# A change to a kernel

A Trainium2 kernel in Tile for eight cores. Each change is traced through the code before it is run; then its result is given, and at the end why.

## The inputs

From the reference program:

~~~python
kernel_name = 'mk_xattn_ffn_d1_seqx_r2_276421'
~~~

The reference program's inputs, by name, type and shape, before any split over the cores:

~~~text
x: bfloat16 [8, 1024, 512]
ctx_1024: bfloat16 [8, 1024, 512]
L0_xattn_Wq: bfloat16 [512, 512]
L0_xattn_bq: bfloat16 [512]
L0_xattn_Wk: bfloat16 [512, 512]
L0_xattn_bk: bfloat16 [512]
L0_xattn_Wv: bfloat16 [512, 512]
L0_xattn_bv: bfloat16 [512]
L0_xattn_Wo: bfloat16 [512, 512]
L0_xattn_bo: bfloat16 [512]
L0_ffn_expert_sel: bfloat16 [16, 512]
L0_ffn_keys: bfloat16 [16, 512, 128]
L0_ffn_values: bfloat16 [16, 128, 512]
L0_ffn_route_scale: bfloat16 [1]
~~~

## The kernel

This version passes the check below.

~~~python
import contextlib
import math
from concourse import bass, mybir
from concourse.libnrt import (PhysicalAddress, get_dma_mask_from_physical, logical_to_physical_core_id)
BF = mybir.dt.bfloat16
F32 = mybir.dt.float32
ALU = mybir.AluOpType
ACTF = mybir.ActivationFunctionType
ENG = mybir.EngineType
def input_shard_spec():
    return {}
def kernel(tc, ins, outs):
    nc = tc.nc
    out = outs[0]
    NB, NH, HD = 8, 16, 32
    SC = 1.0 / math.sqrt(HD)
    xall = ins["x"].rearrange("r (b p) d -> r p b d", p=128)
    call = ins["ctx_1024"].rearrange("r (b p) d -> r p b d", p=128)
    def xv(lo, hi, r):
        return xall[bass.ds(r, 1), :, lo:hi, :].rearrange("r p b d -> p (r b) d")
    def cv(lo, hi, r):
        return call[bass.ds(r, 1), :, lo:hi, :].rearrange("r p b d -> p (r b) d")
    wv = {n: ins["L0_xattn_W" + n].rearrange("(c p) m -> p c m", p=128) for n in "qkvo"}
    keysv = ins["L0_ffn_keys"].rearrange("e (c p) h -> p e c h", p=128)
    valsv = ins["L0_ffn_values"].rearrange("e p d -> p e d")
    pieces = [(b, 0, 512) for b in range(6)] + [(b, u, 256) for b in (6, 7) for u in (0, 256)]
    NP = len(pieces)
    stage = [nc.dram_tensor(f"stage{k}", [7, 128, w], BF) for k, (_, _, w) in enumerate(pieces)]
    stage.append(nc.dram_tensor("stagef", [7, 128, 1], F32))
    FULL = 128.0 * 128.0
    gdr = [nc.dram_tensor(f"gdr{c}", [16, 256], BF) for c in range(4)]
    with contextlib.ExitStack() as es:
        cst = es.enter_context(tc.sbuf_pool(name="cst", bufs=1))
        wk = es.enter_context(tc.sbuf_pool(name="wk", bufs=2))
        ps = es.enter_context(tc.psum_pool(name="ps", bufs=1))
        def k4(shape, name):
            return wk.tile(shape, BF, name=name, tag="k4", bufs=9)
        XT = cst.tile([128, NB, 512], BF, name="XT")
        xt = [XT[:, i, :] for i in range(NB)]
        xb = [cst.tile([128, 512], F32, name=f"xb{i}") for i in range(NB)]
        ctxt = [k4([128, 4, 512], f"ctx{i}") for i in range(2)]
        W = {n: k4([128, 4, 512], f"W{n}") for n in "kqv"}
        W["o"] = cst.tile([128, 4, 512], BF, name="Wo")
        keys = cst.tile([128, 16, 4, 128], BF, name="keys")
        vals = cst.tile([128, 16, 512], BF, name="vals")
        brow = cst.tile([8, 128], BF, name="brow")
        bo_bc = cst.tile([128, 512], BF, name="bo_bc")
        bv_bc = cst.tile([128, 512], BF, name="bv_bc")
        rs_bf = cst.tile([128, 1], BF, name="rs_bf")
        sel = cst.tile([16, 512], BF, name="sel")
        regions = contextlib.ExitStack()
        regions.enter_context(tc.manual_schedule(engines={ENG.PE, ENG.Activation, ENG.DVE, ENG.Pool, ENG.SP}))
        for arm in tc.SwitchCoreId([ENG.SP], n=128):
            r = arm.logical % 8
            nc.sync.dma_start(out=XT[:, 0:2], in_=xall[r, :, 0:2, :])
            nc.sync.dma_start(out=ctxt[0][:, 0:2], in_=call[r, :, 0:2, :])
        nc.scalar.dma_start(out=brow[4:8, :], in_=ins["L0_xattn_bk"].rearrange("(c p) -> c p", p=128))
        nc.scalar.dma_start(out=brow[0:4, :], in_=ins["L0_xattn_bq"].rearrange("(c p) -> c p", p=128))
        nc.sync.dma_start(out=W["k"][:], in_=wv["k"])
        nc.sync.dma_start(out=W["q"][:], in_=wv["q"])
        pid = nc.sync.partition_id()
        ident = cst.tile([128, 128], BF, name="ident")
        nc.gpsimd.memset(ident[:], 1.0)
        nc.gpsimd.affine_select(out=ident[:], in_=ident[:], pattern=[[-1, 128]], compare_op=ALU.is_equal, fill=0.0, base=0, channel_multiplier=1)
        nhalf = cst.tile([128, 1], F32, name="nhalf")
        nc.gpsimd.memset(nhalf[:], -0.5)
        nc.sync.dma_start(out=XT[:, 2:4], in_=xv(2, 4, pid))
        nc.sync.dma_start(out=ctxt[0][:, 2:4], in_=cv(2, 4, pid))
        nc.sync.dma_start(out=W["v"][:], in_=wv["v"])
        nc.sync.dma_start(out=XT[:, 4:8], in_=xv(4, 8, pid))
        nc.gpsimd.dma_start(out=bv_bc[:], in_=ins["L0_xattn_bv"][:].partition_broadcast(128))
        nc.gpsimd.dma_start(out=bo_bc[:], in_=ins["L0_xattn_bo"][:].partition_broadcast(128))
        nc.gpsimd.dma_start(out=sel[:], in_=ins["L0_ffn_expert_sel"][:, :])
        nc.gpsimd.dma_start(out=rs_bf[:], in_=ins["L0_ffn_route_scale"][:].partition_broadcast(128))
        nc.sync.dma_start(out=W["o"][:], in_=wv["o"])
        nc.sync.dma_start(out=ctxt[1][:], in_=cv(4, 8, pid))
        for q in range(2):
            nc.sync.dma_start(out=keys[:, 8 * q:8 * q + 8], in_=keysv[:, 8 * q:8 * q + 8])
        for q in range(2):
            nc.sync.dma_start(out=vals[:, 8 * q:8 * q + 8], in_=valsv[:, 8 * q:8 * q + 8])
        def fp(shape, dt=F32, name="f"):
            return ps.tile(shape, dt, name=name, tag="F", bufs=3)
        ap_ = fp
        Vt = [cst.tile([128, NH, HD + 1], BF, name=f"V{j}") for j in range(NB)]
        for j in range(NB):
            nc.gpsimd.memset(Vt[j][:, :, HD:HD + 1], 1.0)
        QT = [cst.tile([128, 1024], BF, name=f"QT{m}") for m in range(4)]
        KT = [cst.tile([128, 1024], BF, name=f"KT{m}") for m in range(4)]
        slow = []
        clock = [0]
        def chain(*items):
            t = clock[0]
            for d, fn in items:
                t += d
                slow.append((t, fn))
        poolq = []
        def pooled(d, fn):
            poolq.append((clock[0] + d, fn))
        def P(force=False):
            k = 0
            while k < len(poolq):
                if force or poolq[k][0] <= clock[0]:
                    poolq.pop(k)[1]()
                else:
                    k += 1
        def S(n):
            P()
            k = 0
            while n and k < len(slow):
                if slow[k][0] <= clock[0]:
                    slow.pop(k)[1]()
                    n -= 1
                else:
                    k += 1
        def drain(test):
            while not test():
                clock[0] += 1
                S(1)
        xns = {}
        def ln(key, src):
            st = wk.tile([128, 6], F32, name="st", bufs=6)
            mv = wk.tile([128, 2], F32, name="mv", bufs=6)
            rstd = wk.tile([128, 1], F32, name="rstd", bufs=6)
            def apply():
                xn = wk.tile([128, 512], BF, name="xn", bufs=5)
                nc.vector.tensor_scalar(out=xn[:], in0=src, scalar1=mv[:, 0:1], scalar2=rstd[:], op0=ALU.subtract, op1=ALU.mult)
                xns[key] = xn
            def power():
                nc.gpsimd.tensor_tensor(out=rstd[:], in0=rstd[:], in1=nhalf[:], op=ALU.pow)
            def eps():
                nc.vector.tensor_scalar(out=rstd[:], in0=mv[:, 1:2], scalar1=1e-5, scalar2=None, op0=ALU.add)
                power()
            chain((0, lambda: nc.vector.bn_stats(out=st[:], in_=src)),
                  (1, lambda: nc.vector.bn_aggr(out=mv[:], in_=st[:])),
                  (1, eps),
                  (4, apply))
        def ln_pair(i, d=0):
            st = wk.tile([128, 2, 6], F32, name="st2", bufs=3)
            mv = wk.tile([128, 2, 2], F32, name="mv2", bufs=3)
            rstd = wk.tile([128, 2, 1], F32, name="rstd2", bufs=3)
            def stats(u):
                nc.vector.bn_stats(out=st[:, u, :], in_=xt[i + u])
            def aggr(u):
                nc.vector.bn_aggr(out=mv[:, u, :], in_=st[:, u, :])
            def eps():
                nc.vector.tensor_scalar(out=rstd[:], in0=mv[:, :, 1:2], scalar1=1e-5, scalar2=None, op0=ALU.add)
                nc.gpsimd.tensor_tensor(out=rstd[:], in0=rstd[:], in1=nhalf[:].unsqueeze(1).to_broadcast([128, 2, 1]), op=ALU.pow)
            def apply(u):
                xn = wk.tile([128, 512], BF, name="xn", bufs=5)
                nc.vector.tensor_scalar(out=xn[:], in0=xt[i + u], scalar1=mv[:, u, 0:1], scalar2=rstd[:, u, :], op0=ALU.subtract, op1=ALU.mult)
                xns["x", i + u] = xn
            def fin():
                eps()
                for u in range(2):
                    lazy["x", i + u] = lambda u=u: apply(u)
            def early():
                for u in range(2):
                    if ("x", i + u) in lazy:
                        lazy.pop(("x", i + u))()
            ops = [lambda: stats(0), lambda: stats(1), lambda: aggr(0), lambda: aggr(1), fin]
            if d:
                chain(*((d if k == 0 else 0, o) for k, o in enumerate(ops)), (3, early))
            else:
                for o in ops:
                    o()
                chain((1, early))
        lazy = {}
        def xn_get(key):
            if key[0] == "x":
                drain(lambda: key in lazy or key in xns)
            if key in lazy:
                lazy.pop(key)()
            drain(lambda: key in xns)
            return xns.pop(key)
        def transp4(pt, src):
            for c in range(4):
                nc.tensor.transpose(pt[:, c, :], src[:, 128 * c:128 * c + 128], ident[:])
        bT = cst.tile([128, 8], F32, name="bT")
        def unit_tr(dst, src, eng):
            pt = fp([128, 4, 128], BF, "pt")
            transp4(pt, src)
            if eng == "a":
                return lambda: nc.scalar.copy(out=dst, in_=pt[:])
            return lambda: nc.vector.tensor_copy(out=dst, in_=pt[:])
        def unit_kq(T, w, bcol, src, q, m2, eng):
            p = fp([128, 2, 256])
            for u in range(2):
                m = 2 * m2 + u
                for c in range(4):
                    nc.tensor.matmul(p[:, u, :], W[w][:, c, 128 * m:128 * m + 128], src[:, c, :], start=(c == 0), stop=(c == 3))
            def ev():
                for u in range(2):
                    m = 2 * m2 + u
                    dst = T[m][:, 256 * q:256 * q + 256]
                    if eng == "a":
                        nc.scalar.activation(out=dst, in_=p[:, u, :], func=ACTF.Identity, bias=bT[:, bcol + m:bcol + m + 1])
                    else:
                        nc.vector.tensor_scalar(out=dst, in0=p[:, u, :], scalar1=bT[:, bcol + m:bcol + m + 1], scalar2=None, op0=ALU.add)
            return ev
        def unit_v(j):
            cT, b = cTq[j // 2], j % 2
            p = fp([128, 512])
            for c in range(4):
                nc.tensor.matmul(p[:], cT[:, c, 128 * b:128 * b + 128], W["v"][:, c, :], start=(c == 0), stop=(c == 3))
            return lambda: nc.vector.tensor_tensor(out=Vt[j][:, :, 0:HD], in0=p[:].rearrange("p (h d) -> p h d", d=HD), in1=bv_bc[:].rearrange("p (h d) -> p h d", d=HD), op=ALU.add)
        queue = []
        pend = []
        later = []
        def flush():
            while pend:
                pend.pop(0)()
        def F(n=1):
            for _ in range(n):
                clock[0] += 1
                if queue:
                    fn, dl = queue.pop(0)
                    if dl < 99:
                        flush()
                    ev = fn()
                    ls = list(later)
                    later.clear()
                    flush()
                    for f in ls:
                        f()
                    if ev is not None:
                        pend.append(ev)
                else:
                    flush()
                S(2)
        cTq = {}
        xTq = {}
        def tr_c(i, eng):
            if i % 2 == 0:
                cTq[i // 2] = wk.tile([128, 4, 256], BF, name="cT", bufs=3)
            return unit_tr(cTq[i // 2][:, :, 128 * (i % 2):128 * (i % 2) + 128], ctxt[i // 4][:, i % 4, :], eng)
        def tr_x(i, eng):
            if i % 2 == 0:
                xTq[i // 2] = wk.tile([128, 4, 256], BF, name="xT", bufs=2)
            return unit_tr(xTq[i // 2][:, :, 128 * (i % 2):128 * (i % 2) + 128], xn_get(("x", i)), eng)
        def put(fn, dl=99):
            queue.append((fn, dl))
        zero = cst.tile([128, 512], BF, name="zero")
        nc.vector.memset(zero[:], 0.0)
        dps = ps.tile([128, 8, HD + 1], F32, name="dps", tag="O", bufs=1)
        def warm(n):
            for _ in range(n):
                nc.tensor.matmul(dps[:].rearrange("p a b -> p (a b)"), zero[:, 0:128], zero[:, 0:264], start=True, stop=True)
        warm(16)
        ln_pair(0)
        for i in range(2):
            put(lambda i=i: tr_c(i, "a"))
        F(2)
        warm(9)
        pb = ap_([128, 8], BF, "pb")
        nc.tensor.transpose(pb[:], brow[:], ident[0:8, 0:8])
        flush()
        put(lambda: unit_kq(KT, "k", 4, cTq[0], 0, 0, "a"))
        put(lambda: tr_x(0, "v"))
        put(lambda: unit_kq(KT, "k", 4, cTq[0], 0, 1, "a"))
        put(lambda: (warm(4), tr_x(1, "v"), ln_pair(2))[1])
        nc.scalar.copy(out=bT[:], in_=pb[:])
        F(4)
        flush()
        warm(4)
        put(lambda: unit_kq(QT, "q", 0, xTq[0], 0, 0, "a"))
        F(1)
        flush()
        drain(lambda: not slow)
        selT = cst.tile([128, 4, 16], BF, name="selT")
        rs = cst.tile([128, 1], F32, name="rs")
        def unit_sel():
            psel = fp([128, 4, 16], BF, "psel")
            for c in range(4):
                nc.tensor.transpose(psel[:, c, :], sel[:, 128 * c:128 * c + 128], ident[0:16, 0:16])
            def ev():
                nc.vector.tensor_copy(out=selT[:], in_=psel[:])
                nc.vector.tensor_copy(out=rs[:], in_=rs_bf[:])
            return ev
        def add_xb(i):
            nc.gpsimd.tensor_tensor(out=xb[i][:], in0=xt[i], in1=bo_bc[:], op=ALU.add)
        def TX(i, e="v"):
            put(lambda: tr_x(i, e), 0)
        def TC(i, e="v"):
            put(lambda: tr_c(i, e), 0)
        def Q(q, m):
            put(lambda: unit_kq(QT, "q", 0, xTq[q], q, m, "v"), 0)
        def K(q, m):
            put(lambda: unit_kq(KT, "k", 4, cTq[q], q, m, "a"), 0)
        def V(j):
            put(lambda: unit_v(j), 0)
        put(lambda: unit_kq(QT, "q", 0, xTq[0], 0, 1, "a"), 0)
        TX(2, "a"), TX(3, "a"), V(0), Q(1, 0), V(1), Q(1, 1)
        TC(2), TC(3), K(1, 0), K(1, 1), V(2), TX(4)
        TX(5), Q(2, 0), Q(2, 1), TC(4), TC(5), put(unit_sel, 0), V(3)
        K(2, 0), K(2, 1), TX(6), TX(7), V(4)
        Q(3, 0), Q(3, 1), TC(6), TC(7), V(5)
        K(3, 0), K(3, 1), V(6), V(7)
        PT = {}
        def scores(j, g):
            if not 0 <= j < NB:
                return
            lo = 128 if j == 0 else 0
            hi = 256 if j == NB - 1 else 384
            q0 = 128 * (j - 1)
            s = ps.tile([128, 4, 512], F32, name="s", tag="S", bufs=1)
            for i in range(4):
                nc.tensor.matmul(s[:, i, lo:hi], KT[g][32 * i:32 * i + 32, 128 * j:128 * j + 128],
                                 QT[g][32 * i:32 * i + 32, q0 + lo:q0 + hi], start=True, stop=True,
                                 tile_position=(32 * i, 0))
            pt = wk.tile([128, 4, 384], BF, name="PT", bufs=15)
            nc.scalar.activation(out=pt[:, :, lo:hi], in_=s[:, :, lo:hi], func=ACTF.Exp, scale=SC)
            def masks():
                if j > 0:
                    nc.gpsimd.affine_select(out=pt[:, :, 0:128], in_=pt[:, :, 0:128], pattern=[[0, 4], [1, 128]], compare_op=ALU.is_ge, fill=0.0, base=0, channel_multiplier=-1)
                if j < NB - 1:
                    nc.gpsimd.affine_select(out=pt[:, :, 256:384], in_=pt[:, :, 256:384], pattern=[[0, 4], [-1, 128]], compare_op=ALU.is_ge, fill=0.0, base=0, channel_multiplier=1)
            pooled(2, masks)
            PT[j, g] = pt
        st = {}
        rcall = cst.tile([128, NB, NH], F32, name="rcall")
        def ok(b):
            return 0 <= b < NB
        def pv(b, h2):
            js = [j for j in (b - 1, b, b + 1) if ok(j)]
            o = ps.tile([128, 8, HD + 1], F32, name="o", tag="O", bufs=1)
            for k in range(8):
                h = 8 * h2 + k
                for j in js:
                    sl = 128 * (b - j + 1)
                    nc.tensor.matmul(o[:, k, :], PT[j, h // 4][:, h % 4, sl:sl + 128], Vt[j][:, h, :], start=(j == js[0]), stop=(j == js[-1]))
            st["o"] = o
        def norm(b, h2):
            o = st["o"]
            if h2 == 0:
                st["ao"] = wk.tile([128, 512], BF, name="ao", bufs=2)
            rc = rcall[:, b, 8 * h2:8 * h2 + 8].unsqueeze(2)
            nc.vector.reciprocal(out=rc, in_=o[:, :, HD:HD + 1])
            nc.vector.tensor_tensor(out=st["ao"][:, 256 * h2:256 * h2 + 256].rearrange("p (h d) -> p h d", d=HD), in0=o[:, :, 0:HD], in1=rc.to_broadcast([128, 8, HD]), op=ALU.mult)
        x2T = {}
        gT = {}
        gbc = {}
        lsd = {}
        def router(a, lg):
            c, u = divmod(a, 2)
            if u == 0:
                lsd[c] = wk.tile([128, 2, 16], F32, name="ls", bufs=2)
            ls = lsd[c]
            nc.vector.tensor_copy(out=ls[:, u, :], in_=lg[:])
            if u == 0:
                return
            ex = wk.tile([128, 2, 16], F32, name="ex", bufs=2)
            m8 = wk.tile([128, 2, 8], F32, name="m8", bufs=2)
            sg = wk.tile([128, 2, 16], F32, name="sg", bufs=2)
            gs = wk.tile([128, 2, 16], F32, name="gs", bufs=2)
            sm = wk.tile([128, 2, 1], F32, name="sm", bufs=2)
            gb = wk.tile([128, 2, 16], BF, name="gb", bufs=2)
            hold = {}
            def vmax(v):
                nc.vector.max(out=m8[:, v, :], in_=ls[:, v, :])
            def pick(v):
                nc.vector.scalar_tensor_tensor(out=gs[:, v, :], in0=ls[:, v, :], scalar=m8[:, v, 3:4], in1=sg[:, v, :], op0=ALU.is_ge, op1=ALU.mult, accum_out=sm[:, v, :])
            def gate(v):
                nc.vector.tensor_scalar(out=gb[:, v, :], in0=gs[:, v, :], scalar1=sm[:, v, :], scalar2=rs[:], op0=ALU.mult, op1=ALU.mult)
            def tr():
                pg = hold["pg"] = ap_([16, 2, 128], BF, "pg")
                for v in range(2):
                    nc.tensor.transpose(pg[:, v, :], gb[:, v, :], ident[:])
            def fin():
                nc.vector.tensor_copy(out=gT[c][:], in_=hold["pg"][:].rearrange("p a b -> p (a b)"))
                nc.sync.dma_start(out=gdr[c][:], in_=gT[c][:])
                gbc[c] = []
                for q in range(2):
                    t = k4([128, 8, 256], "gbc")
                    nc.sync.dma_start(out=t[:], in_=gdr[c][8 * q:8 * q + 8, :].partition_broadcast(128))
                    gbc[c].append(t)
                queue_ffn(c)
            nc.scalar.activation(out=ex[:], in_=ls[:], func=ACTF.Exp, scale=-1.0)
            chain((0, lambda: vmax(0)), (0, lambda: vmax(1)),
                  (0, lambda: nc.vector.tensor_scalar(out=ex[:], in0=ex[:], scalar1=1.0, scalar2=None, op0=ALU.add)),
                  (1, lambda: nc.vector.reciprocal(out=sg[:], in_=ex[:])),
                  (0, lambda: pick(0)), (0, lambda: pick(1)),
                  (1, lambda: nc.vector.tensor_scalar(out=sm[:], in0=sm[:], scalar1=1e-9, scalar2=None, op0=ALU.max)),
                  (0, lambda: nc.vector.reciprocal(out=sm[:], in_=sm[:])),
                  (0, lambda: gate(0)), (0, lambda: gate(1)),
                  (1, tr), (1, fin))
        cc = regions.enter_context(tc.collective(replica_groups=[list(range(8))], shared_outs=[s[:] for s in stage], sems=NP + 1))
        XL = cst.tile([128, 4, 256], BF, name="XL")
        flag = cst.tile([128, 1], F32, name="flag")
        frow = cst.tile([1, 8], F32, name="frow")
        nc.vector.memset(frow[:], FULL)
        ones = cst.tile([128, 128], BF, name="ones")
        nc.vector.memset(ones[:], 1.0)
        def src(c):
            return flag[:] if c == NP else xt[c] if c < 6 else XL[:, c - 6, :]
        def unit_flag():
            lo = wk.tile([128, NB, NH], F32, name="lo", bufs=1)
            cnt = wk.tile([128, 1], F32, name="cnt", bufs=1)
            cb = wk.tile([128, 1], BF, name="cb", bufs=1)
            nc.vector.tensor_scalar(out=lo[:], in0=rcall[:], scalar1=1e-30, scalar2=None, op0=ALU.is_ge)
            nc.vector.scalar_tensor_tensor(out=lo[:], in0=rcall[:], scalar=1e30, in1=lo[:], op0=ALU.is_le, op1=ALU.mult, accum_out=cnt[:])
            nc.vector.tensor_copy(out=cb[:], in_=cnt[:])
            def tr():
                pf = fp([128, 1], F32, "pf")
                nc.tensor.matmul(pf[:], ones[:], cb[:], start=True, stop=True)
                def ev():
                    nc.vector.tensor_copy(out=flag[:], in_=pf[:])
                    later.append(lambda: send(NP))
                    stores.append(NP)
                return ev
            queue.insert(min(3, len(queue)), (tr, 99))
        def send(c):
            for arm in tc.SwitchCoreId([ENG.Pool], n=128):
                lg = arm.logical
                r = lg % 8
                dst = logical_to_physical_core_id(lg - r, arm.node_id_4, trn_type="TRN2")
                me = arm.pa.phys
                if r != 0:
                    mask = get_dma_mask_from_physical(me, dst)
                    pa = PhysicalAddress.from_phys(dst)
                    cc.remote_dma(stage[c][r - 1], src(c), remote_sem=cc.sems[c], pid=pa.pnc, routing_id=pa.rid, dma_engine_mask=mask)
                else:
                    cc.wait_entry_barrier(synchronizes=[stage[c][:]])
                    n = sum(bin(get_dma_mask_from_physical(logical_to_physical_core_id(lg + q, arm.node_id_4, trn_type="TRN2"), me)).count("1") for q in range(1, 8))
                    cc.wait_inc(cc.sems[c], n, acquire=[stage[c][:]])
        def store(cs):
            with tc.If(pid == 0):
                for c in cs:
                    if c == NP:
                        nc.sync.dma_start(out=frow[0:1, 0:1], in_=flag[0:1, :])
                        nc.sync.dma_start(out=frow[0:1, 1:8], in_=stage[NP][:, 0:1, :].rearrange("q o z -> (o z) q"), allow_slow_non_contiguous=True)
                        continue
                    i, c0, w = pieces[c]
                    nc.sync.dma_start(out=out[0, 128 * i:128 * i + 128, c0:c0 + w], in_=src(c))
                    nc.sync.dma_start(out=out[1:8, 128 * i:128 * i + 128, c0:c0 + w], in_=stage[c][:])
        stores = []
        sent = {}
        def flush_stores(s):
            ready = [c for c in stores if sent.setdefault(c, s) < s]
            if ready:
                store(ready)
                for c in ready:
                    stores.remove(c)
        def queue_ffn(c):
            hT = [None, None]
            def f1(k):
                if k % 4 == 0:
                    hT[k // 4] = k4([128, 8, 256], "hT")
                p = fp([128, 2, 256])
                for u in range(2):
                    for cc_ in range(4):
                        nc.tensor.matmul(p[:, u, :], keys[:, 2 * k + u, cc_, :], x2T[c][:, cc_, :], start=(cc_ == 0), stop=(cc_ == 3))
                kk = 2 * (k % 4)
                h = hT[k // 4]
                g = gbc[c][k // 4]
                return lambda: nc.vector.scalar_tensor_tensor(out=h[:, kk:kk + 2, :], in0=p[:], scalar=0.0, in1=g[:, kk:kk + 2, :], op0=ALU.max, op1=ALU.mult)
            hold = {}
            def f2(b, k):
                i = 2 * c + b
                if k == 0:
                    hold[b] = fp([128, 512])
                p = hold[b]
                for e in range(4 * k, 4 * k + 4):
                    nc.tensor.matmul(p[:], hT[e // 8][:, e % 8, 128 * b:128 * b + 128], vals[:, e, :], start=(e == 0), stop=(e == 15))
                if k < 3:
                    return None
                def ev():
                    nc.vector.tensor_tensor(out=xt[i], in0=p[:], in1=xb[i][:], op=ALU.add)
                    later.append(lambda: send(i))
                    stores.append(i)
                return ev
            def f2h(b, u, k):
                cs = slice(256 * u, 256 * u + 256)
                n = 6 + 2 * b + u
                if k == 0:
                    hold["h", b, u] = fp([128, 256])
                p = hold["h", b, u]
                for e in range(8 * k, 8 * k + 8):
                    nc.tensor.matmul(p[:], hT[e // 8][:, e % 8, 128 * b:128 * b + 128], vals[:, e, cs], start=(e == 0), stop=(e == 15))
                if k < 1:
                    return None
                def ev():
                    nc.vector.tensor_tensor(out=XL[:, n - 6, :], in0=p[:], in1=xb[6 + b][:, cs], op=ALU.add)
                    later.append(lambda: send(n))
                    stores.append(n)
                return ev
            for k in range(8):
                put(lambda k=k: f1(k))
            for b in range(2):
                if c == 3:
                    for u in range(2):
                        for k in range(2):
                            put(lambda b=b, u=u, k=k: f2h(b, u, k))
                    continue
                for k in range(4):
                    put(lambda b=b, k=k: f2(b, k))
        def slot(s, T):
            b = s - 2
            a = s - 3
            flush()
            P(True)
            done = [0]
            def FF():
                n = T[done[0]]
                done[0] += 1
                if n:
                    F(n)
                elif s < 2:
                    clock[0] += 1
                    flush()
                    S(2)
                    d = fp([128, 512], F32, "d")
                    for _ in range(2):
                        nc.tensor.matmul(d[:], zero[:, 0:128], zero[:], start=True, stop=True)
                else:
                    clock[0] += 1
                    flush()
                    S(2)
            scores(s, 0)
            if ok(b):
                pv(b, 0)
            FF()
            if ok(b):
                norm(b, 0)
            if s < 1:
                ln_pair(4, 2)
                ln_pair(6, 18)
            scores(s, 1)
            if ok(b):
                pv(b, 1)
            FF()
            if ok(b):
                norm(b, 1)
            if ok(a):
                c = a // 2
                if a % 2 == 0:
                    x2T[c] = wk.tile([128, 4, 256], BF, name="x2T", bufs=2)
                    gT[c] = wk.tile([16, 256], BF, name="gT", bufs=2)
            scores(s, 2)
            FF()
            if ok(b):
                pt = ap_([128, 4, 128], BF, "pt")
                transp4(pt, st["ao"])
            FF()
            if ok(b):
                aoT = wk.tile([128, 4, 128], BF, name="aoT", bufs=2)
                nc.vector.tensor_copy(out=aoT[:], in_=pt[:])
            FF()
            if ok(b):
                p = ap_([128, 512])
                for cc_ in range(4):
                    nc.tensor.matmul(p[:], aoT[:, cc_, :], W["o"][:, cc_, :], start=(cc_ == 0), stop=(cc_ == 3))
            FF()
            scores(s, 3)
            if ok(b):
                nc.vector.tensor_tensor(out=xb[b][:], in0=p[:], in1=xb[b][:], op=ALU.add)
                ln(("y", b), xb[b][:])
            if ok(a):
                xn = xn_get(("y", a))
                pt = ap_([128, 4, 128], BF, "pt")
                transp4(pt, xn)
            FF()
            if ok(a):
                nc.vector.tensor_copy(out=x2T[c][:, :, 128 * (a % 2):128 * (a % 2) + 128], in_=pt[:])
                lg = ap_([128, 16], F32, "lg")
                for cc_ in range(4):
                    nc.tensor.matmul(lg[:], x2T[c][:, cc_, 128 * (a % 2):128 * (a % 2) + 128], selT[:, cc_, :], start=(cc_ == 0), stop=(cc_ == 3))
            FF()
            if ok(a):
                router(a, lg)
        pooled(9, lambda: add_xb(0))
        E = (1, 1, 0, 1, 1, 0, 1, 0)
        G = (2, 1, 1, 0, 1, 1, 1, 1)
        for s, T in enumerate([(2, 2, 2, 0, 0, 0, 1, 0), (2, 1, 1, 0, 0, 0, 1, 1), (2, 1, 0, 1, 1, 1, 1, 0), E, E,
                               (1, 1, 0, 0, 1, 0, 0, 0), (1, 1, 1, 0, 1, 1, 1, 1), (1, 1, 1, 0, 1, 1, 1, 1), G, G, G]):
            slot(s, T)
            if s == 9:
                unit_flag()
            if s == 10:
                for _ in range(3):
                    F(1)
            if s < 7:
                pooled(4, lambda s=s: add_xb(s + 1))
            flush_stores(s)
        drain(lambda: not slow)
        P(True)
        k = 0
        while queue:
            F(1)
            k += 1
            flush_stores(100 + k // 2)
        flush()
        for f in later:
            f()
        for c in list(stores):
            store([c])
        def tr_to(dst, src):
            pt = fp([128, 4, 128], BF, "pt")
            transp4(pt, src)
            nc.vector.tensor_copy(out=dst, in_=pt[:])
        def norm_rows(src):
            s6 = wk.tile([128, 6], F32, name="st", bufs=6)
            mv = wk.tile([128, 2], F32, name="mv", bufs=6)
            rstd = wk.tile([128, 1], F32, name="rstd", bufs=6)
            xn = wk.tile([128, 512], BF, name="xn", bufs=5)
            nc.vector.bn_stats(out=s6[:], in_=src)
            nc.vector.bn_aggr(out=mv[:], in_=s6[:])
            nc.vector.tensor_scalar(out=rstd[:], in0=mv[:, 1:2], scalar1=1e-5, scalar2=None, op0=ALU.add)
            nc.gpsimd.tensor_tensor(out=rstd[:], in0=rstd[:], in1=nhalf[:], op=ALU.pow)
            nc.vector.tensor_scalar(out=xn[:], in0=src, scalar1=mv[:, 0:1], scalar2=rstd[:], op0=ALU.subtract, op1=ALU.mult)
            return xn
        def exact_batch(r):
            nc.sync.dma_start(out=XT[:], in_=xv(0, NB, r))
            ct = [k4([128, 4, 512], "ct") for _ in range(2)]
            for u in range(2):
                nc.sync.dma_start(out=ct[u][:], in_=cv(4 * u, 4 * u + 4, r))
            for i in range(NB):
                blk = slice(128 * i, 128 * i + 128)
                for kind in range(2):
                    T = wk.tile([128, 4, 128], BF, name="aoT", bufs=2)
                    tr_to(T[:], norm_rows(xt[i]) if kind else ct[i // 4][:, i % 4, :])
                    p = fp([128, 4, 128])
                    for m in range(4):
                        for c in range(4):
                            nc.tensor.matmul(p[:, m, :], W["q" if kind else "k"][:, c, 128 * m:128 * m + 128], T[:, c, :], start=(c == 0), stop=(c == 3))
                    for m in range(4):
                        bc = m + (0 if kind else 4)
                        nc.vector.tensor_scalar(out=(QT if kind else KT)[m][:, blk], in0=p[:, m, :], scalar1=bT[:, bc:bc + 1], scalar2=None, op0=ALU.add)
                    if not kind:
                        p = fp([128, 512])
                        for c in range(4):
                            nc.tensor.matmul(p[:], T[:, c, :], W["v"][:, c, :], start=(c == 0), stop=(c == 3))
                        nc.vector.tensor_tensor(out=Vt[i][:, :, 0:HD], in0=p[:].rearrange("p (h d) -> p h d", d=HD), in1=bv_bc[:].rearrange("p (h d) -> p h d", d=HD), op=ALU.add)
                add_xb(i)
            for i in range(NB):
                exact_block(r, i)
        def exact_block(r, i):
            js = [j for j in (i - 1, i, i + 1) if ok(j)]
            nk = 128 * len(js)
            k0 = 128 * js[0]
            ao = wk.tile([128, 512], BF, name="ao", bufs=2)
            for h in range(NH):
                g, u = divmod(h, 4)
                rows = slice(32 * u, 32 * u + 32)
                p = fp([128, 384])
                nc.tensor.matmul(p[:, 0:nk], QT[g][rows, 128 * i:128 * i + 128], KT[g][rows, k0:k0 + nk], start=True, stop=True, tile_position=(32 * u, 0))
                sc = wk.tile([128, 384], F32, name="sc", tag="k4", bufs=9)
                nc.vector.tensor_scalar(out=sc[:, 0:nk], in0=p[:, 0:nk], scalar1=SC, scalar2=None, op0=ALU.mult)
                if i > 0:
                    nc.gpsimd.affine_select(out=sc[:, 0:128], in_=sc[:, 0:128], pattern=[[1, 128]], compare_op=ALU.is_ge, fill=-1e9, base=0, channel_multiplier=-1)
                if i < NB - 1:
                    nc.gpsimd.affine_select(out=sc[:, nk - 128:nk], in_=sc[:, nk - 128:nk], pattern=[[-1, 128]], compare_op=ALU.is_ge, fill=-1e9, base=0, channel_multiplier=1)
                mx = wk.tile([128, 1], F32, name="mx", bufs=2)
                nc.vector.tensor_reduce(out=mx[:], in_=sc[:, 0:nk], axis=mybir.AxisListType.X, op=ALU.max)
                nc.vector.tensor_scalar(out=mx[:], in0=mx[:], scalar1=-1.0, scalar2=None, op0=ALU.mult)
                pb_ = wk.tile([128, 4, 128], BF, name="eP", tag="k4", bufs=9)
                sm_ = wk.tile([128, 1], F32, name="es", bufs=2)
                nc.scalar.activation(out=pb_[:].rearrange("p a b -> p (a b)")[:, 0:nk], in_=sc[:, 0:nk], func=ACTF.Exp, bias=mx[:], accum_out=sm_[:])
                pt = fp([128, 4, 128], BF, "pt")
                for k in range(len(js)):
                    nc.tensor.transpose(pt[:, k, :], pb_[:, k, :], ident[:])
                pT = wk.tile([128, 4, 128], BF, name="ePT", tag="k4", bufs=9)
                nc.vector.tensor_copy(out=pT[:, 0:len(js), :], in_=pt[:, 0:len(js), :])
                o = fp([128, HD])
                for k, j in enumerate(js):
                    nc.tensor.matmul(o[:], pT[:, k, :], Vt[j][:, h, 0:HD], start=(k == 0), stop=(k == len(js) - 1))
                rc = wk.tile([128, 1], F32, name="er", bufs=2)
                nc.vector.reciprocal(out=rc[:], in_=sm_[:])
                nc.vector.tensor_scalar(out=ao[:, 32 * h:32 * h + 32], in0=o[:], scalar1=rc[:], scalar2=None, op0=ALU.mult)
            aoT = wk.tile([128, 4, 128], BF, name="aoT", bufs=2)
            tr_to(aoT[:], ao)
            p = fp([128, 512])
            for c in range(4):
                nc.tensor.matmul(p[:], aoT[:, c, :], W["o"][:, c, :], start=(c == 0), stop=(c == 3))
            nc.vector.tensor_tensor(out=xb[i][:], in0=p[:], in1=xb[i][:], op=ALU.add)
            yT = wk.tile([128, 4, 128], BF, name="aoT", bufs=2)
            tr_to(yT[:], norm_rows(xb[i][:]))
            lg = fp([128, 16], F32, "lg")
            for c in range(4):
                nc.tensor.matmul(lg[:], yT[:, c, :], selT[:, c, :], start=(c == 0), stop=(c == 3))
            ls = wk.tile([128, 16], F32, name="els", bufs=1)
            ex = wk.tile([128, 16], F32, name="eex", bufs=1)
            m8 = wk.tile([128, 8], F32, name="em8", bufs=1)
            gs = wk.tile([128, 16], F32, name="egs", bufs=1)
            sm = wk.tile([128, 1], F32, name="esm", bufs=1)
            nc.vector.tensor_copy(out=ls[:], in_=lg[:])
            nc.vector.max(out=m8[:], in_=ls[:])
            nc.scalar.activation(out=ex[:], in_=ls[:], func=ACTF.Exp, scale=-1.0)
            nc.vector.tensor_scalar(out=ex[:], in0=ex[:], scalar1=1.0, scalar2=None, op0=ALU.add)
            nc.vector.reciprocal(out=ex[:], in_=ex[:])
            nc.vector.scalar_tensor_tensor(out=gs[:], in0=ls[:], scalar=m8[:, 3:4], in1=ex[:], op0=ALU.is_ge, op1=ALU.mult, accum_out=sm[:])
            nc.vector.tensor_scalar(out=sm[:], in0=sm[:], scalar1=1e-9, scalar2=None, op0=ALU.max)
            nc.vector.reciprocal(out=sm[:], in_=sm[:])
            nc.vector.tensor_scalar(out=gs[:], in0=gs[:], scalar1=sm[:], scalar2=rs[:], op0=ALU.mult, op1=ALU.mult)
            acc = ps.tile([128, 4, 512], F32, name="acc", tag="S", bufs=1)
            for g in range(4):
                p = fp([128, 4, 128])
                for u in range(4):
                    for c in range(4):
                        nc.tensor.matmul(p[:, u, :], yT[:, c, :], keys[:, 4 * g + u, c, :], start=(c == 0), stop=(c == 3))
                hg = wk.tile([128, 4, 128], BF, name="hg", tag="k4", bufs=9)
                for u in range(4):
                    nc.vector.tensor_scalar(out=hg[:, u, :], in0=p[:, u, :], scalar1=0.0, scalar2=gs[:, 4 * g + u:4 * g + u + 1], op0=ALU.max, op1=ALU.mult)
                hT = wk.tile([128, 4, 128], BF, name="hTe", tag="k4", bufs=9)
                tr_to(hT[:], hg[:].rearrange("p a b -> p (a b)"))
                for u in range(4):
                    e = 4 * g + u
                    nc.tensor.matmul(acc[:, 0, :], hT[:, u, :], vals[:, e, :], start=(e == 0), stop=(e == 15))
            oe = wk.tile([128, 512], BF, name="ao", bufs=2)
            nc.vector.tensor_tensor(out=oe[:], in0=acc[:, 0, :], in1=xb[i][:], op=ALU.add)
            nc.sync.dma_start(out=out[bass.ds(r, 1), 128 * i:128 * i + 128, :].rearrange("r p d -> p (r d)"), in_=oe[:])
        low = cst.tile([1, 1], F32, name="low")
        badi = cst.tile([1, 1], mybir.dt.int32, name="badi")
        nc.vector.tensor_reduce(out=low[:], in_=frow[:], axis=mybir.AxisListType.X, op=ALU.min)
        nc.vector.tensor_scalar(out=badi[:], in0=low[:], scalar1=FULL - 0.5, scalar2=None, op0=ALU.is_lt)
        regions.close()
        bad = nc.values_load(badi[0:1, 0:1], min_val=0, max_val=1)
        with tc.If(bad > 0):
            for n in "kqv":
                W[n] = k4([128, 4, 512], "W" + n)
                nc.sync.dma_start(out=W[n][:], in_=wv[n])
            with tc.For_i(0, NB) as r:
                exact_batch(r)
~~~

## The check

Each version is built for the chip and then run in the instruction-level simulator with its race detector on. The run must end, and the outputs must be finite and agree with the reference within bounds. A version can fail by a data race, a semaphore race, a deadlock, NaN or inf, wrong values, a read of memory that it has not written, or a refusal by the build. The simulator fills memory that was never written with NaN and refuses most reads of bytes that still belong to an earlier tile. Tile gives a tile its slot at its first write; tiles of one tag take their slots in the order in which the code first writes them, while other ready work may be reordered; a deadlock over slots is found when the kernel is built. The race detector takes semaphore waits and drains, with what follows from them, as order. Queue order serves between TensorE's matmuls and transposes, except in the row-tile case below; on another engine it does not order a compute instruction's write after an earlier compute instruction's read, whatever the distance. It also counts as data races, when nothing orders them, two engines on one PSUM bank and 32-partition quadrant, reads included; two matmuls from different row tiles of one tiling mode into one bank and quadrant; and two Pool instructions in which different Q7 cores both read or both write the same 16 partitions, the cores being counted from each operand's start partition. A wait on an engine's compute instruction covers its earlier compute instructions. Most reads of SBUF or PSUM bytes last written under another tensor's name are refused, padding included.

## Change 1, to the kernel above

~~~diff
--- before.py
+++ after.py
@@ -23,7 +23,7 @@
     wv = {n: ins["L0_xattn_W" + n].rearrange("(c p) m -> p c m", p=128) for n in "qkvo"}
     keysv = ins["L0_ffn_keys"].rearrange("e (c p) h -> p e c h", p=128)
     valsv = ins["L0_ffn_values"].rearrange("e p d -> p e d")
-    pieces = [(b, 0, 512) for b in range(6)] + [(b, u, 256) for b in (6, 7) for u in (0, 256)]
+    pieces = [(b, 0, 512) for b in range(6)] + [(6, 0, 256), (6, 256, 256), (7, 0, 256), (7, 256, 128), (7, 384, 128)]
     NP = len(pieces)
     stage = [nc.dram_tensor(f"stage{k}", [7, 128, w], BF) for k, (_, _, w) in enumerate(pieces)]
     stage.append(nc.dram_tensor("stagef", [7, 128, 1], F32))
@@ -56,8 +56,9 @@
             nc.sync.dma_start(out=ctxt[0][:, 0:2], in_=call[r, :, 0:2, :])
         nc.scalar.dma_start(out=brow[4:8, :], in_=ins["L0_xattn_bk"].rearrange("(c p) -> c p", p=128))
         nc.scalar.dma_start(out=brow[0:4, :], in_=ins["L0_xattn_bq"].rearrange("(c p) -> c p", p=128))
-        nc.sync.dma_start(out=W["k"][:], in_=wv["k"])
-        nc.sync.dma_start(out=W["q"][:], in_=wv["q"])
+        for u in range(2):
+            for n in "kq":
+                nc.sync.dma_start(out=W[n][:, :, 256 * u:256 * u + 256], in_=wv[n][:, :, 256 * u:256 * u + 256])
         pid = nc.sync.partition_id()
         ident = cst.tile([128, 128], BF, name="ident")
         nc.gpsimd.memset(ident[:], 1.0)
@@ -67,11 +68,11 @@
         nc.sync.dma_start(out=XT[:, 2:4], in_=xv(2, 4, pid))
         nc.sync.dma_start(out=ctxt[0][:, 2:4], in_=cv(2, 4, pid))
         nc.sync.dma_start(out=W["v"][:], in_=wv["v"])
+        nc.sync.dma_start(out=bv_bc[:], in_=ins["L0_xattn_bv"][:].partition_broadcast(128))
         nc.sync.dma_start(out=XT[:, 4:8], in_=xv(4, 8, pid))
-        nc.gpsimd.dma_start(out=bv_bc[:], in_=ins["L0_xattn_bv"][:].partition_broadcast(128))
-        nc.gpsimd.dma_start(out=bo_bc[:], in_=ins["L0_xattn_bo"][:].partition_broadcast(128))
-        nc.gpsimd.dma_start(out=sel[:], in_=ins["L0_ffn_expert_sel"][:, :])
-        nc.gpsimd.dma_start(out=rs_bf[:], in_=ins["L0_ffn_route_scale"][:].partition_broadcast(128))
+        nc.sync.dma_start(out=bo_bc[:], in_=ins["L0_xattn_bo"][:].partition_broadcast(128))
+        nc.sync.dma_start(out=sel[:], in_=ins["L0_ffn_expert_sel"][:, :])
+        nc.sync.dma_start(out=rs_bf[:], in_=ins["L0_ffn_route_scale"][:].partition_broadcast(128))
         nc.sync.dma_start(out=W["o"][:], in_=wv["o"])
         nc.sync.dma_start(out=ctxt[1][:], in_=cv(4, 8, pid))
         for q in range(2):
@@ -132,8 +133,8 @@
                 power()
             chain((0, lambda: nc.vector.bn_stats(out=st[:], in_=src)),
                   (1, lambda: nc.vector.bn_aggr(out=mv[:], in_=st[:])),
-                  (1, eps),
-                  (4, apply))
+                  (0, eps),
+                  (2, apply))
         def ln_pair(i, d=0):
             st = wk.tile([128, 2, 6], F32, name="st2", bufs=3)
             mv = wk.tile([128, 2, 2], F32, name="mv2", bufs=3)
@@ -245,27 +246,41 @@
         def warm(n):
             for _ in range(n):
                 nc.tensor.matmul(dps[:].rearrange("p a b -> p (a b)"), zero[:, 0:128], zero[:, 0:264], start=True, stop=True)
-        warm(16)
-        ln_pair(0)
+        warm(14)
+        lnf = []
+        for i in range(2):
+            st0 = wk.tile([128, 6], F32, name="st", bufs=6)
+            mv0 = wk.tile([128, 2], F32, name="mv", bufs=6)
+            rstd0 = wk.tile([128, 1], F32, name="rstd", bufs=6)
+            nc.vector.bn_stats(out=st0[:], in_=xt[i])
+            nc.vector.bn_aggr(out=mv0[:], in_=st0[:])
+            nc.vector.tensor_scalar(out=rstd0[:], in0=mv0[:, 1:2], scalar1=1e-5, scalar2=None, op0=ALU.add)
+            nc.gpsimd.tensor_tensor(out=rstd0[:], in0=rstd0[:], in1=nhalf[:], op=ALU.pow)
+            lnf.append((mv0, rstd0))
         for i in range(2):
             put(lambda i=i: tr_c(i, "a"))
         F(2)
-        warm(9)
+        for i in range(2):
+            xn = wk.tile([128, 512], BF, name="xn", bufs=5)
+            nc.vector.tensor_scalar(out=xn[:], in0=xt[i], scalar1=lnf[i][0][:, 0:1], scalar2=lnf[i][1][:], op0=ALU.subtract, op1=ALU.mult)
+            xns["x", i] = xn
+            if i == 0:
+                e0 = tr_x(0, "v")
+                e0()
         pb = ap_([128, 8], BF, "pb")
         nc.tensor.transpose(pb[:], brow[:], ident[0:8, 0:8])
         flush()
+        nc.scalar.copy(out=bT[:], in_=pb[:])
         put(lambda: unit_kq(KT, "k", 4, cTq[0], 0, 0, "a"))
-        put(lambda: tr_x(0, "v"))
-        put(lambda: unit_kq(KT, "k", 4, cTq[0], 0, 1, "a"))
-        put(lambda: (warm(4), tr_x(1, "v"), ln_pair(2))[1])
-        nc.scalar.copy(out=bT[:], in_=pb[:])
-        F(4)
+        F(1)
+        put(lambda: tr_x(1, "v"))
+        F(1)
         flush()
-        warm(4)
+        warm(3)
         put(lambda: unit_kq(QT, "q", 0, xTq[0], 0, 0, "a"))
         F(1)
         flush()
-        drain(lambda: not slow)
+        ln_pair(2)
         selT = cst.tile([128, 4, 16], BF, name="selT")
         rs = cst.tile([128, 1], F32, name="rs")
         def unit_sel():
@@ -288,13 +303,12 @@
             put(lambda: unit_kq(KT, "k", 4, cTq[q], q, m, "a"), 0)
         def V(j):
             put(lambda: unit_v(j), 0)
-        put(lambda: unit_kq(QT, "q", 0, xTq[0], 0, 1, "a"), 0)
-        TX(2, "a"), TX(3, "a"), V(0), Q(1, 0), V(1), Q(1, 1)
-        TC(2), TC(3), K(1, 0), K(1, 1), V(2), TX(4)
-        TX(5), Q(2, 0), Q(2, 1), TC(4), TC(5), put(unit_sel, 0), V(3)
-        K(2, 0), K(2, 1), TX(6), TX(7), V(4)
-        Q(3, 0), Q(3, 1), TC(6), TC(7), V(5)
-        K(3, 0), K(3, 1), V(6), V(7)
+        K(0, 1), put(lambda: unit_kq(QT, "q", 0, xTq[0], 0, 1, "v"), 0), TC(2), TC(3)
+        TX(2), TX(3), Q(1, 0), Q(1, 1), V(0), K(1, 0), V(1), K(1, 1)
+        TX(4), TX(5), V(2), Q(2, 0), Q(2, 1), TC(4)
+        TC(5), V(3), K(2, 0), K(2, 1), put(unit_sel, 0)
+        TX(6), TX(7), V(4), Q(3, 0), Q(3, 1)
+        TC(6), TC(7), V(5), K(3, 0), K(3, 1), V(6), V(7)
         PT = {}
         def scores(j, g):
             if not 0 <= j < NB:
@@ -341,6 +355,7 @@
         gbc = {}
         lsd = {}
         def router(a, lg):
+            print('SLOT router',a,clock[0],[t for t,_ in slow])
             c, u = divmod(a, 2)
             if u == 0:
                 lsd[c] = wk.tile([128, 2, 16], F32, name="ls", bufs=2)
@@ -373,6 +388,7 @@
                     t = k4([128, 8, 256], "gbc")
                     nc.sync.dma_start(out=t[:], in_=gdr[c][8 * q:8 * q + 8, :].partition_broadcast(128))
                     gbc[c].append(t)
+                print('PUSH',c,len(queue))
                 queue_ffn(c)
             nc.scalar.activation(out=ex[:], in_=ls[:], func=ACTF.Exp, scale=-1.0)
             chain((0, lambda: vmax(0)), (0, lambda: vmax(1)),
@@ -384,14 +400,17 @@
                   (0, lambda: gate(0)), (0, lambda: gate(1)),
                   (1, tr), (1, fin))
         cc = regions.enter_context(tc.collective(replica_groups=[list(range(8))], shared_outs=[s[:] for s in stage], sems=NP + 1))
-        XL = cst.tile([128, 4, 256], BF, name="XL")
+        XL = cst.tile([128, 2, 512], BF, name="XL")
         flag = cst.tile([128, 1], F32, name="flag")
         frow = cst.tile([1, 8], F32, name="frow")
         nc.vector.memset(frow[:], FULL)
         ones = cst.tile([128, 128], BF, name="ones")
         nc.vector.memset(ones[:], 1.0)
         def src(c):
-            return flag[:] if c == NP else xt[c] if c < 6 else XL[:, c - 6, :]
+            if c == NP:
+                return flag[:]
+            i, c0, w = pieces[c]
+            return xt[c] if c < 6 else XL[:, i - 6, c0:c0 + w]
         def unit_flag():
             lo = wk.tile([128, NB, NH], F32, name="lo", bufs=1)
             cnt = wk.tile([128, 1], F32, name="cnt", bufs=1)
@@ -468,18 +487,18 @@
                     later.append(lambda: send(i))
                     stores.append(i)
                 return ev
-            def f2h(b, u, k):
-                cs = slice(256 * u, 256 * u + 256)
-                n = 6 + 2 * b + u
+            def f2h(n, k, nk):
+                i, c0, w = pieces[n]
+                b = i - 6
                 if k == 0:
-                    hold["h", b, u] = fp([128, 256])
-                p = hold["h", b, u]
-                for e in range(8 * k, 8 * k + 8):
-                    nc.tensor.matmul(p[:], hT[e // 8][:, e % 8, 128 * b:128 * b + 128], vals[:, e, cs], start=(e == 0), stop=(e == 15))
-                if k < 1:
+                    hold["h", n] = fp([128, 256])
+                p = hold["h", n]
+                for e in range(16 // nk * k, 16 // nk * (k + 1)):
+                    nc.tensor.matmul(p[:, 0:w], hT[e // 8][:, e % 8, 128 * b:128 * b + 128], vals[:, e, c0:c0 + w], start=(e == 0), stop=(e == 15))
+                if k < nk - 1:
                     return None
                 def ev():
-                    nc.vector.tensor_tensor(out=XL[:, n - 6, :], in0=p[:], in1=xb[6 + b][:, cs], op=ALU.add)
+                    nc.vector.tensor_tensor(out=XL[:, b, c0:c0 + w], in0=p[:, 0:w], in1=xb[i][:, c0:c0 + w], op=ALU.add)
                     later.append(lambda: send(n))
                     stores.append(n)
                 return ev
@@ -487,9 +506,11 @@
                 put(lambda k=k: f1(k))
             for b in range(2):
                 if c == 3:
-                    for u in range(2):
-                        for k in range(2):
-                            put(lambda b=b, u=u, k=k: f2h(b, u, k))
+                    for n in range(6, NP):
+                        nk = pieces[n][2] // 128
+                        if pieces[n][0] == 6 + b:
+                            for k in range(nk):
+                                put(lambda n=n, k=k, nk=nk: f2h(n, k, nk))
                     continue
                 for k in range(4):
                     put(lambda b=b, k=k: f2(b, k))
@@ -530,54 +551,50 @@
             FF()
             if ok(b):
                 norm(b, 1)
+            scores(s, 2)
             if ok(a):
                 c = a // 2
                 if a % 2 == 0:
-                    x2T[c] = wk.tile([128, 4, 256], BF, name="x2T", bufs=2)
+                    x2T[c] = wk.tile([128, 4, 256], BF, name="x2T", bufs=3)
                     gT[c] = wk.tile([16, 256], BF, name="gT", bufs=2)
-            scores(s, 2)
-            FF()
+                xn = xn_get(("y", a))
+                py = ap_([128, 4, 128], BF, "pt")
+                transp4(py, xn)
             if ok(b):
                 pt = ap_([128, 4, 128], BF, "pt")
                 transp4(pt, st["ao"])
+            if ok(a):
+                nc.vector.tensor_copy(out=x2T[c][:, :, 128 * (a % 2):128 * (a % 2) + 128], in_=py[:])
             FF()
             if ok(b):
                 aoT = wk.tile([128, 4, 128], BF, name="aoT", bufs=2)
                 nc.vector.tensor_copy(out=aoT[:], in_=pt[:])
             FF()
+            scores(s, 3)
             if ok(b):
                 p = ap_([128, 512])
                 for cc_ in range(4):
                     nc.tensor.matmul(p[:], aoT[:, cc_, :], W["o"][:, cc_, :], start=(cc_ == 0), stop=(cc_ == 3))
+            if ok(a):
+                lg = ap_([128, 16], F32, "lg")
+                for cc_ in range(4):
+                    nc.tensor.matmul(lg[:], x2T[c][:, cc_, 128 * (a % 2):128 * (a % 2) + 128], selT[:, cc_, :], start=(cc_ == 0), stop=(cc_ == 3))
             FF()
-            scores(s, 3)
             if ok(b):
                 nc.vector.tensor_tensor(out=xb[b][:], in0=p[:], in1=xb[b][:], op=ALU.add)
                 ln(("y", b), xb[b][:])
             if ok(a):
-                xn = xn_get(("y", a))
-                pt = ap_([128, 4, 128], BF, "pt")
-                transp4(pt, xn)
+                router(a, lg)
             FF()
-            if ok(a):
-                nc.vector.tensor_copy(out=x2T[c][:, :, 128 * (a % 2):128 * (a % 2) + 128], in_=pt[:])
-                lg = ap_([128, 16], F32, "lg")
-                for cc_ in range(4):
-                    nc.tensor.matmul(lg[:], x2T[c][:, cc_, 128 * (a % 2):128 * (a % 2) + 128], selT[:, cc_, :], start=(cc_ == 0), stop=(cc_ == 3))
-            FF()
-            if ok(a):
-                router(a, lg)
         pooled(9, lambda: add_xb(0))
-        E = (1, 1, 0, 1, 1, 0, 1, 0)
-        G = (2, 1, 1, 0, 1, 1, 1, 1)
-        for s, T in enumerate([(2, 2, 2, 0, 0, 0, 1, 0), (2, 1, 1, 0, 0, 0, 1, 1), (2, 1, 0, 1, 1, 1, 1, 0), E, E,
-                               (1, 1, 0, 0, 1, 0, 0, 0), (1, 1, 1, 0, 1, 1, 1, 1), (1, 1, 1, 0, 1, 1, 1, 1), G, G, G]):
+        G = (2, 1, 1, 1, 2, 1)
+        A = (1, 1, 1, 1, 1, 1)
+        E = (1, 1, 1, 0, 1, 1)
+        for s, T in enumerate([A, A, A, E, E, E, A, G, G, G, G, G]):
+            print('SLOT',s,len(queue),clock[0],len(slow))
             slot(s, T)
             if s == 9:
                 unit_flag()
-            if s == 10:
-                for _ in range(3):
-                    F(1)
             if s < 7:
                 pooled(4, lambda s=s: add_xb(s + 1))
             flush_stores(s)
~~~

### Trace

1. Hunks, in order.
- `pieces`: piece (7,256) splits in two. NP goes from 10 to 11, so there are 12 stage tensors and 12 semaphores.
- W["k"] and W["q"] load in column halves.
- Four constant loads move from the Pool queue to the SP queue.
- `ln` delays shrink to (0,1,0,2).
- The prologue normalises blocks 0 and 1 inline, using tags st, mv, rstd, xn, F, cT and xT.
- K(0,1) moves into the queue ahead of Q(0,1), and the queue is reordered.
- Three prints are added.
- XL becomes [128,2,512], and `src` and `f2h` index by piece.
- `slot` now has six FF calls. The y transpose moves next to the ao transpose, `lg` next to the projection, and x2T gets bufs=3.
- T becomes 12 tuples of six, and the three extra F(1) go.

2. Weight halves: u=0 and 1 cover columns 0:512 of both tensors, so every byte is written. `unit_kq(...,0,0)` reads columns 0:256, and m2=1 reads 256:512. The source runs are 512 B. Closed.

3. Moved loads: bv_bc, bo_bc, sel and rs_bf stay bf16 to bf16, so no cast is asked of SP. `partition_broadcast` is a source with repeats, which the Trainium skill's DMA page allows. Tile orders the readers. Closed.

4. Prologue order. `lnf` holds (mv0, rstd0). bn_stats, bn_aggr, the add and the Pool pow precede the apply, and `nhalf` is set earlier. Tag st has 6 buffers and two are taken. F(2) runs tr_c(0), then tr_c(1). With dl=99, the first F appends ev0; the second runs its fn and then flushes ev0. Pending is then ev1, one F tile.
`e0 = tr_x(0,"v")`: xn_get finds ("x",0) in xns, as the first drain tests `key in lazy or key in xns`. That allocates xTq[0] and a second F tile, and e0 evicts it at once. pb is a third tile. `flush()` evicts ev1, and the copy to bT evicts pb. At most three tiles are live. Closed.

5. bT before use: the copy is issued before the first kq eviction. The first F(1) runs kq K(0,0); cTq[0] is complete after ev1. Its eviction waits in pend; the next F(1) runs tr_x(1), then flushes K and appends the x eviction; `flush()` empties it. Q(0,0) then reads a complete xTq[0]. Closed.

6. ln_pair(2) has no d: five direct ops and chain((1, early)). It fills lazy for blocks 2 and 3. Nothing is left in `slow` from earlier. The queue has K(0,1), Q(0,1), TC2, TC3, TX2, TX3 and so on. xT has two buffers: xTq[1] is written at TX2, after Q(0,1) is the last reader of xTq[0] apart from xTq[0] itself. xTq[2] (TX4) follows Q(0,1), and xTq[3] (TX6) follows Q(1,1). cT has three buffers: cTq[3] (TC6) needs cTq[0]'s last read, V(1), which is earlier. Closed.

7. Queue needs by slot. The list has 4+8+6+5+5+7 = 35 units; print 'SLOT' runs only at trace time. Numbering: K01=1, Q01=2, TC2,TC3=3,4, TX2,TX3=5,6, Q10,Q11=7,8, V0=9, K10=10, V1=11, K11=12, TX4,TX5=13,14, V2=15, Q20,Q21=16,17, TC4=18, TC5=19, V3=20, K20,K21=21,22, sel=23, TX6,TX7=24,25, V4=26, Q30,Q31=27,28, TC6,TC7=29,30, V5=31, K30,K31=32,33, V6,V7=34,35.
Slot 0 with A does six units. `scores(0,0)` reads KT[0] 0:128 and QT[0] 0:256: both were evicted. scores(0,1) comes after one FF: same m2=0 data. scores(0,2) comes after two FFs and needs K01 and Q01.

8. Is Q01 evicted before scores(0,2)? The second FF runs F(1): Q01 has dl=0, so K01's eviction is flushed first, then Q01's matmuls, and `pend.append(ev)` leaves its eviction pending. No flush lies between that and `scores(s, 2)` in `slot`: after FF come `norm` (off), then `scores(s, 2)` directly. scores(0,2) reads `QT[2][..., 0:256]`, whose eviction comes only in the third FF. In the order traced, the read precedes the first write.

9. Does an earlier unit shift this? Before slot 0 the queue is emptied: the two prologue tr_c units ran in F(2), K(0,0) and tr_x(1) in their F(1) calls, and Q(0,0) in its own. So queue[0] is K(0,1) when `slot(0, A)` begins with `flush()`. FF one takes T[0]=1: K(0,1). FF two takes T[1]=1: Q(0,1). The count stands. In the passing code T[0]=2 consumed Q(0,1) first and the next units flushed it.

10. Could QT[2] have been written elsewhere? `unit_kq(QT,"q",0,xTq[0],0,0)` writes m=0,1 only; m2=1 writes m=2,3 at columns 0:256. No memset touches QT. For KT[2], K01's eviction was flushed inside the second FF before Q01's matmuls, so it is written. For QT[2], `scores(0,2)` has i=0..3 with q0=-128, lo=128, hi=384, hence columns 0:256, all unwritten when the matmul is traced. Tile derives dependencies from trace order, so no edge makes the matmul wait for the later eviction; the later write is instead ordered after the read.

11. Remaining places. Piece indexing: pieces 6..10 give XL widths 256,256,256,128,128; `src(9)` is XL[:,1,256:384], matching stage9 [7,128,128]. nk is 2,2,2,1,1, and 16//nk covers all 16 experts. `hold["h", n]` is [128,256] and only 0:w is read. Flag column: `frow[0:1,1:8]` unchanged. Closed.

12. F slots in slot ≥3: py, pt and one pending or held tile make three, and a router `pg` still live beside an f2 hold tile could make four. That depends on the clock in late slots, after slot 0, so it does not change which fault is met first.

13. Later scores: slot 1's scores(1,0) reads QT[0] 0:384, thus Q10 (unit 7). After slot 0 six units are done; slot 1 begins with flush, and scores(1,0) precedes its first FF, which runs unit 7. So Q(1,0) is not even issued, and QT[0] columns 256:384 are likewise unwritten. KT[0] 128:256 is written by K(0,0). This is a second and wider instance of the same fault.

14. Weighing. Certain on every schedule: scores(0,2) reads QT[2] columns 0:256 before any write, and scores(1,0) reads QT[0] 256:384 before any write. QT is a `cst` tile that a later eviction writes, so the read meets memory never written (or, for a tile whose slot comes at its first write, other columns of it). For QT[2] no write at all precedes the read. The possible slot shortage of step 12 ranks below. The forecast is a read of unwritten memory; a build that refuses a tile read before its first write would be the alternative shape of the same fault.

Verdict before the run: it reads memory that it has not written, or goes out of bounds (chance of passing: 4 in 100).

### Result

The version deadlocked.

~~~text
concourse.bass_interp.DeadlockException: Deadlock detected!
Tile pg_1792 (needed by I-1793, InstMatmult from kernel.py::382) is waiting for a slot of tag 'F' of pool 'ps' (bufs=3); all of that tag's slots are held by f_1755, f_1771, lg_1776.
If the tiles on a line above must be live at the same time, raise bufs= for their tag or give some of them another tag.
Core 0, ins I-1794, InstMatmult from kernel.py::382 deadlocked waiting for instruction I-1793, InstMatmult from kernel.py::382 to start in instruction I-1794
Core 0, ins I-1795, InstTensorCopy from kernel.py::384 deadlocked waiting for instruction I-1793, InstMatmult from kernel.py::382 to complete in instruction I-1795
Core 0, ins I-1795, InstTensorCopy from kernel.py::384 deadlocked waiting for instruction I-1794, InstMatmult from kernel.py::382 to complete in instruction I-1795
Core 0, ins I-1796, InstDMACopy from kernel.py::385 deadlocked waiting for instruction I-1795, InstTensorCopy from kernel.py::384 to complete in instruction I-1796
Core 0, ins I-1798, InstDMACopy from kernel.py::389 deadlocked waiting for instruction I-1796, InstDMACopy from kernel.py::385 to complete in instruction I-1798
Core 0, ins I-1800, InstDMACopy from kernel.py::389 deadlocked waiting for instruction I-1796, InstDMACopy from kernel.py::385 to complete in instruction I-1800
Core 0, ins I-1800, InstDMACopy from kernel.py::389 deadlocked waiting for instruction I-1798, InstDMACopy from kernel.py::389 to start in instruction I-1800
Core 0, ins I-1801, InstTensorTensor from kernel.py::584 deadlocked waiting for instruction I-1795, InstTensorCopy from kernel.py::384 to start in instruction I-1801
Core 0, ins I-1806, InstTensorCopy from kernel.py::363 deadlocked waiting for instruction I-1801, InstTensorTensor from kernel.py::584 to start in instruction I-1806
Core 0, ins I-1807, InstMatmult from kernel.py::482 deadlocked waiting for instruction I
~~~

## Trying a fix

All three slots of F are held when I-1793, the first `pg` transpose, needs one: f_1771 is the projection `p`, read by I-1801 (line 584); lg_1776 is read by I-1806 (line 363); f_1755 is likely an `f2` tile. The message is cut after I-1807. The change put `p` and `lg` before one `FF()`, whose `S(2)` can trace `tr` and `fin`; I-1801 then queues behind `fin`'s copy I-1795. A repair must free `lg` before that `FF()`; the one tried here also does not carry `pg` into a later allocation. PSUM has no fourth F bank. Steps 8 and 13 hold too: `QT` is read before its evictions. Likewise, slot 3 traces `lg` before `unit_sel` writes `selT`. Seven units in slot 0 and an earlier `unit_sel` cure both.

~~~diff
--- before.py
+++ after.py
@@ -307,5 +307,5 @@
         TX(2), TX(3), Q(1, 0), Q(1, 1), V(0), K(1, 0), V(1), K(1, 1)
         TX(4), TX(5), V(2), Q(2, 0), Q(2, 1), TC(4)
-        TC(5), V(3), K(2, 0), K(2, 1), put(unit_sel, 0)
+        TC(5), V(3), put(unit_sel, 0), K(2, 0), K(2, 1)
         TX(6), TX(7), V(4), Q(3, 0), Q(3, 1)
         TC(6), TC(7), V(5), K(3, 0), K(3, 1), V(6), V(7)
@@ -355,11 +355,12 @@
         gbc = {}
         lsd = {}
-        def router(a, lg):
-            print('SLOT router',a,clock[0],[t for t,_ in slow])
+        def take_lg(a, lg):
             c, u = divmod(a, 2)
             if u == 0:
                 lsd[c] = wk.tile([128, 2, 16], F32, name="ls", bufs=2)
+            nc.vector.tensor_copy(out=lsd[c][:, u, :], in_=lg[:])
+        def router(a):
+            c, u = divmod(a, 2)
             ls = lsd[c]
-            nc.vector.tensor_copy(out=ls[:, u, :], in_=lg[:])
             if u == 0:
                 return
@@ -399,5 +400,5 @@
                   (0, lambda: nc.vector.reciprocal(out=sm[:], in_=sm[:])),
                   (0, lambda: gate(0)), (0, lambda: gate(1)),
-                  (1, tr), (1, fin))
+                  (1, lambda: (tr(), fin())))
         cc = regions.enter_context(tc.collective(replica_groups=[list(range(8))], shared_outs=[s[:] for s in stage], sems=NP + 1))
         XL = cst.tile([128, 2, 512], BF, name="XL")
@@ -580,4 +581,5 @@
                 for cc_ in range(4):
                     nc.tensor.matmul(lg[:], x2T[c][:, cc_, 128 * (a % 2):128 * (a % 2) + 128], selT[:, cc_, :], start=(cc_ == 0), stop=(cc_ == 3))
+                take_lg(a, lg)
             FF()
             if ok(b):
@@ -585,5 +587,5 @@
                 ln(("y", b), xb[b][:])
             if ok(a):
-                router(a, lg)
+                router(a)
             FF()
         pooled(9, lambda: add_xb(0))
@@ -591,5 +593,5 @@
         A = (1, 1, 1, 1, 1, 1)
         E = (1, 1, 1, 0, 1, 1)
-        for s, T in enumerate([A, A, A, E, E, E, A, G, G, G, G, G]):
+        for s, T in enumerate([(2, 1, 1, 1, 1, 1), A, A, E, E, E, A, G, G, G, G, G]):
             print('SLOT',s,len(queue),clock[0],len(slow))
             slot(s, T)
~~~

At the crowded `FF()` only `p`, one unit tile and a short-lived `pg` remain, three in all; `pg` is copied out before anything else allocates. K(0,1) and Q(0,1) are evicted before `scores(0, 2)`, Q(1,0) before slot 1, Q(1,1) before `scores(1, 2)`, and `selT` before the first `lg`. The shifted counts still meet every later score and value read. Remaining risks are the twelve semaphores, the space for the third `x2T`, and a slot cycle in another tag. Chance of passing: 77 in 100.

The patched version passed the check.

The run confirms the patch as a whole; it was not run on a chip. It cures the slot cycle and the early reads, but no hunk was tested alone. "A repair must free `lg`" is too strong: holding `tr` back would also do. Q(1,0) is evicted by slot 1's opening `flush()`, not "before slot 1". DVE now waits for `lg`, and then for `pg`, without unit work between. Two `print` calls remain to be removed.

## Why change 1 failed

The deciding rule is the message's: every slot of a tag is held, and no holder can be released before the waiting tile's first write. `manual_schedule` fixes the order that closes the cycle. The third holder is an accumulator that `f2` keeps in `hold`: its number puts it before `p`, and `F` flushes every eviction left by an earlier unit before `S(2)`. Before the change, `p` was evicted before `lg` was made, so only one slot-body tile crossed an `FF()`.

On a chip. The build stops while the instructions are being ordered, so no program exists and nothing reaches a chip.

The trace in hindsight. Step 12 went wrong. It closed with "That depends on the clock in late slots, after slot 0, so it does not change which fault is met first". A deadlock over slots is found while the kernel is built, so its slot number is no measure against a read found in simulation. Step 12 counted `py` with `pt`, but never `p` with `lg`. Listing live F tiles at the `FF()` after `lg`, plus the `tr` that `S(2)` may run, gives four against three. Step 14 ranked the faults wrongly for the same reason.

The reads in steps 8 and 13 do stand in the printed code, and the trace missed three more. `scores(1, 1)` and `scores(1, 2)` read `QT` while the evictions of Q(1,0) and Q(1,1) are still pending. In slot 3 `lg` reads `selT`, though `unit_sel`, unit 23, is run only by the sixth `FF()`. Their outcome without the patch was not run. The patched version has none of them: slot 0 becomes `(2, 1, 1, 1, 1, 1)`, so Q(0,1) is flushed by the second `FF()`; Q(1,0) is run by the sixth `FF()` and flushed as slot 1 opens; Q(1,1) is run by the first `FF()` of slot 1 and flushed by the second; and `unit_sel`, now unit 21, is run by the second `FF()` of slot 3 and flushed by the third.

To carry over. When a change moves a tile's allocation or its last use in a hand-ordered schedule, count the tag's live tiles at every point that allocates from it, deferred work included. Rank a slot deadlock found at build ahead of any fault that only simulation can show.
